# A change to a kernel

A Trainium2 kernel in raw Bass. Each change is traced through the code before it is run; then its result is given, and at the end why.

## The inputs

From the reference program:

~~~python
kernel_name = 'mk_decoder_postln_d2_seqx_r8_3e023a'
~~~

The reference program's inputs, by name, type and shape:

~~~text
x: float32 [4, 512, 128]
ctx_1024: float32 [4, 77, 128]
L0_attn_ln_gamma: float32 [128]
L0_attn_ln_beta: float32 [128]
L0_attn_Wq: float32 [128, 1024]
L0_attn_Wk: float32 [128, 1024]
L0_attn_Wv: float32 [128, 1024]
L0_attn_Wo: float32 [1024, 128]
L0_xattn_Wq: float32 [128, 1024]
L0_xattn_bq: float32 [1024]
L0_xattn_Wk: float32 [128, 1024]
L0_xattn_bk: float32 [1024]
L0_xattn_Wv: float32 [128, 1024]
L0_xattn_bv: float32 [1024]
L0_xattn_Wo: float32 [1024, 128]
L0_xattn_bo: float32 [128]
L0_xattn_ln_gamma: float32 [128]
L0_xattn_ln_beta: float32 [128]
L0_ffn_router_w: float32 [8, 128]
L0_ffn_w1: float32 [8, 512, 128]
L0_ffn_b1: float32 [8, 512]
L0_ffn_w2: float32 [8, 128, 512]
L0_ffn_b2: float32 [8, 128]
L1_attn_Wq: float32 [128, 1024]
L1_attn_Wk: float32 [128, 1024]
L1_attn_Wv: float32 [128, 1024]
L1_attn_Wg: float32 [128, 1024]
L1_attn_Wa: float32 [128, 16]
L1_attn_ba: float32 [16]
L1_attn_Wo: float32 [1024, 128]
L1_attn_gn_w: float32 [1024]
L1_attn_gn_b: float32 [1024]
L1_xattn_Wq: float32 [128, 512]
L1_xattn_Wk: float32 [128, 512]
L1_xattn_Wv: float32 [128, 512]
L1_xattn_Wo: float32 [512, 128]
L1_xattn_bo: float32 [128]
L1_ffn_Wr: float32 [128, 8]
L1_ffn_br: float32 [8]
L1_ffn_W1: float32 [8, 128, 256]
L1_ffn_b1: float32 [8, 256]
L1_ffn_W2: float32 [8, 256, 128]
L1_ffn_b2: float32 [8, 128]
~~~

## The kernel

This version passes the check below. Parts that the changes do not touch are left out, as marked.

~~~python
from contextlib import ExitStack
import concourse.bass as bass
from concourse import mybir
P = 128
ALU = mybir.AluOpType
ACT = mybir.ActivationFunctionType
AX = mybir.AxisListType.X
F32 = mybir.dt.float32
BF16 = mybir.dt.bfloat16
U32 = mybir.dt.uint32
F32R = mybir.dt.float32r
NB = 4
S = 512
NT = S // P
D = 128
DH = 64
C = 77
H = 16
NPAIR = H // 2
HX1 = 8
E = 8
FT0 = 4
FT1 = 2
EPS = 1e-5
UNITS = H * NT
# ... lines 26 to 35 stand in the diff
PW = H * C + P - C + 1
COLS = {}
_n = 0
for _name, _w in (("ln_g", 1), ("ln_b", 1), ("bq", 8), ("bk", 8), ("bv", 8), ("bo0", 1),
                  ("gn_w", 8), ("gn_b", 8), ("bo1", 1)):
    COLS[_name] = (_n, _n + _w)
    _n += _w
NCOLS = _n
# ... lines 44 to 51 stand in the diff
    with ExitStack() as ctx:
        def sb(name, shape, dt=F32):
            return ctx.enter_context(nc.sbuf_tensor(name, shape, dt))
        sems = {}
        def sem(name):
            if name not in sems:
                sems[name] = ctx.enter_context(nc.semaphore(name))
            return sems[name]
        bank = [ctx.enter_context(nc.psum_tensor(f"bank{i}", [P, S], F32)) for i in range(8)]
        x_all = sb("x_all", [P, NB * NT, D])
        xT_all = sb("xT_all", [P, NB, S])
        yT = sb("yT", [P, S])
        res = sb("res", [P, NT, D])
# ... lines 65 to 67 left out
        W0 = sb("W0", [P, 8192])
# ... lines 69 to 74 left out
        mask = sb("mask", [P, S], BF16)
        ident_b = sb("ident_b", [P, P], BF16)
        sel = sb("sel", [P, H], BF16)
# ... lines 78 to 81 left out
        rt = sb("rt", [P, 12, 4, 8])
        ri = sb("ri", [P, 4, 8], U32)
        work = sb("work", [P, WORK])
        gat = sb("gat", [P, 2 * NT * 2 * D])
        oh = sb("oh", [P, NB * NT * 2 * E])
        rk = sb("rk", [P, NB * NT * 2])
        ef = sb("ef", [P, NB * NT * 2])
# ... lines 89 to 100 stand in the diff
            return cols[:, COLS[name][0] + i:COLS[name][0] + i + 1]
        def const(name, src=cst, start=0):
            a, b = CONSTS[name]
            return src[:, a - start:b - start]
        ident = const("ident")
        upto = const("upto")
        after = const("after")
        block = const("block")
        iota = const("iota")
        def carve(at, n, count=1):
            return [work[:, at + i * n:at + (i + 1) * n] for i in range(count)], at + n * count
# ... lines 112 to 120 left out
        (kdB,), a = carve(0, NPAIR * NB * 2 * C)
        (vcB,), a = carve(a, NB * H * DH)
        (ptB,), a = carve(a, H * S)
        pB, a = carve(a, PW, 3)
        q_at = a = (max(a, end_a) + 7) // 8 * 8
        (qTB,), a = carve(a, NPAIR * S)
# ... lines 127 to 140 stand in the diff
        vD, a = carve(0, NT * S, 2)
        qTD, a = carve(a, S, 2)
        kTD, a = carve(a, S, 2)
# ... lines 144 to 163 left out
        def v3(ap, n):
            return ap.rearrange("p (n k) -> p n k", n=n)
        wqA, wkA, wvA, woA = (W0[:, i * 1024:(i + 1) * 1024] for i in range(4))
        wqB, wkB, wvB, woB = (W1[:, i * 1024:(i + 1) * 1024] for i in range(4))
        wM = [W0[:, i * WIDE:(i + 1) * WIDE] for i in range(NW)]
# ... lines 169 to 171 left out
        Q, K, V_, GATE = range(4)
        D_SPLITS = [(V_, 0), (Q, 0), (K, 0), (GATE, 0), (V_, 1), (Q, 1), (K, 1), (GATE, 1)]
        wqE, wkE, wvE, woE = (W0[:, i * 512:(i + 1) * 512] for i in range(4))
        ctxT = sb("ctxT", [P, NB * C])
        def out_w(ph):
            return {0: woA, 1: woB, 3: woD, 4: woE}[ph]
        def o_slot(w, p):
            if w // NB == 3:
                s = (8 * (w % NB) + p) % 12
                return OT[:, s, :] if s < 8 else oxD[s - 8]
# ... lines 182 to 194 stand in the diff
                if 0 <= k < 5:
                    for s in range(2 * k, 2 * k + 2):
                        tail(w0 + b, s)
        def tail_steps(w):
            if w // NB in (1, 4) and w % NB < NB - 1:
                return (0, 2, 4, 6, 8)
            return TAIL[(w + 1) // NB]
        V_STEPS = ((49, 51, 57, 59), (17, 19, 25, 27))
        def yn(w):
            return w if w < PC else w - NB
        def out_pieces(w):
            return 4 if w < NB - 1 else 1
        y_ready, yT_ready, yt_ready = sem("y_ready"), sem("yT_ready"), sem("yt_ready")
        x_ready, xTp_ready, xT_ready = sem("x_ready"), sem("xTp_ready"), sem("xT_ready")
        dve_chain, act_chain, pool_chain = sem("dve_chain"), sem("act_chain"), sem("pool_chain")
        dma_in = {k: sem("dma_" + k) for k in ("x0", "x", "small", "masks", "late", "woA",
                                               "A", "B", "D", "E", "zero", "out")}
# ... lines 212 to 221 stand in the diff
            for name, value in ENDS[ph - 1]:
                eng.wait_ge(sem(name), value)
        def per_pair(a, m_, b):
            n = NT * m_["k"]
            return a[:, b * n:(b + 1) * n].rearrange("p (t k) -> p t k", t=NT)
# ... lines 227 to 229 left out
        def pair(m_, b, t, k):
            i = (b * NT + t) * m_["k"] + k
            return slice(i, i + 1)
        def gathered(m_, b, t, k):
            i = ((b % (4 // m_["k"])) * NT + t) * m_["k"] + k
            return gat[:, i * D:(i + 1) * D]
        owner = {}
        where = {}
# ... lines 238 to 251 left out
        def _(sp):
            sp.dma_start(x_all[:, 0:4, :], T["x"][0].rearrange("(t p) d -> p t d", p=P)).then_inc(dma_in["x0"], 16)
            for i, n in ((0, "L0_attn_Wq"), (2, "L0_attn_Wv")):
                sp.dma_start(W0[:, i * 1024:(i + 1) * 1024], T[n]).then_inc(dma_in["A"], 16)
            for b in range(1, NB):
                sp.dma_start(x_all[:, 4 * b:4 * b + 4, :], T["x"][b].rearrange("(t p) d -> p t d", p=P))\
                    .then_inc(dma_in["x"], 16)
            sp.dma_start(v3(woA, 8), T["L0_attn_Wo"].rearrange("(n p) d -> p n d", p=P)).then_inc(dma_in["woA"], 16)
            sp.dma_start(rows[:, :], T["rows"].partition_broadcast(P)).then_inc(dma_in["late"], 16)
            sp.dma_start(rw[:, :], T["narrow"]).then_inc(dma_in["late"], 16)
            sp.dma_start(ctxT[:, :], T["ctxT"]).then_inc(dma_in["B"], 16)
            for i, n in enumerate(("L0_xattn_Wq", "L0_xattn_Wk", "L0_xattn_Wv")):
# ... lines 264 to 289 stand in the diff
            sp.dma_start(v3(woD, 8), T["L1_attn_Wo"].rearrange("(n p) d -> p n d", p=P)).then_inc(dma_in["D"], 16)
            moe_weights(MOE[2])
            enter(sp, 3)
            for i, n in enumerate(("L1_xattn_Wq", "L1_xattn_Wk", "L1_xattn_Wv")):
                sp.dma_start(W0[:, i * 512:(i + 1) * 512], T[n]).then_inc(dma_in["E"], 16)
            sp.dma_start(v3(woE, 4), T["L1_xattn_Wo"].rearrange("(n p) d -> p n d", p=P)).then_inc(dma_in["E"], 16)
            moe_weights(MOE[5])
            for b in range(NB):
                sp.wait_ge(x_ready, PF + b + 1)
                sp.dma_start(T["out"][b].rearrange("(t p) d -> p t d", p=P), x_all[:, 4 * b:4 * b + 4, :])\
                    .then_inc(dma_in["out"], 16)
            sp.wait_ge(dma_in["out"], 16 * NB)
        @block_ctx.tensor
        def _(pe):
            mm = nc.tensor.matmul
            def tail(w, s, last=False):
                ph = w // NB
                at = tail_steps(w)
                k, pieces = s - at[0], out_pieces(w)
                if 0 <= k < pieces and ph in (0, 1, 3, 4):
# ... lines 310 to 316 left out
                    if k == pieces - 1:
                        m.then_inc(y_ready, 1)
                if s == at[1]:
                    pe.wait_ge(yT_ready, yn(w) + 1)
                    out = take_next(pe, ("yt", w), sem("sum_done"), yn(w) + 1)
# ... lines 322 to 471 left out
            def cross(ph):
                c = CROSS[ph]
                n, w0 = c["n"], c["w0"]
# ... lines 475 to 497 left out
            def moe_logits(m_, b):
                n, r = m_["n"], m_["r"]
                pe.wait_ge(xT_ready, m_["w0"] - NB + b + 1)
                out = take_next(pe, (n + "lg", b), sem("M_lg"), m_["b0"] + b + 1)
                for t in range(NT):
                    m = mm(out[:, t * E:(t + 1) * E], xT_all[:, b, t * P:(t + 1) * P], rw[:, r * E:(r + 1) * E],
                           start=True, stop=True)
                m.then_inc(sem("M_lgp"), 1)
            def moe_prefix(m_, b):
                pe.wait_ge(sem("M_oh"), m_["b0"] + b + 1)
                out = take_next(pe, (m_["n"] + "pre", b), sem("M_prer"), m_["b0"] + b + 1)
                n = NT * E
                mm(out[:, 0:n], upto, msum[:, :], start=True, stop=True)
                mm(out[:, n:2 * n], upto, msum[:, :], start=True, stop=False)
# ... lines 512 to 527 stand in the diff
                pe.wait_ge(sem("M_h"), J + 1)
                out = take(pe, 3 + J % 2, sem("M_y"), J + 1)
                for f in range(ft):
                    m = mm(out[:, 0:D], hTM[J % 3][:, f * P:(f + 1) * P], wM[J % NW][:, (ft + f) * P:(ft + f + 1) * P],
                           start=(f == 0), stop=(f == ft - 1))
# ... lines 533 to 553 stand in the diff
                for t in range(NT):
                    m = mm(out[:, t * H:(t + 1) * H], xT_all[:, b, t * P:(t + 1) * P], rw[:, 16:32], start=True, stop=True)
                m.then_inc(sem("d_al"), 1)
            def d_sums(b):
# ... lines 558 to 564 left out
                mm(out[:, 64:128], after, spD[3], start=True, stop=True).then_inc(sem("d_lcp"), 1)
# ... lines 566 to 569 left out
            def d_v(b, hf, t):
# ... lines 571 to 573 left out
                r, at = slice(t * P, (t + 1) * P), V_ * 1024 + hf * S
                mm(out[:, :], xh_D[b % 2][:, r], wD_high[:, at:at + S], start=True, stop=False)
                mm(out[:, :], xl_D[b % 2][:, r], wD_high[:, at:at + S], start=False, stop=False)
                mm(out[:, :], xh_D[b % 2][:, r], W1_low[:, at:at + S], start=False, stop=True).then_inc(sem("d_vp"), 1)
# ... lines 578 to 625 left out
            def d_out(g):
# ... lines 627 to 631 left out
                for c in range(NT):
# ... lines 633 to 635 left out
                    for hh in range(2):
                        at = hh * S + c * P
# ... lines 638 to 641 left out
            def d_mean(k, i):
                pe.wait_ge(sem("d_gs"), 2 * k + i + 1)
                out = take_next(pe, ("d_gn", 2 * k + i), sem("d_gr"), 2 * k + i + 1)
                src = gnD[0][:, 4 * (k % 2):4 * (k % 2) + 4] if i == 0 else gnD[2][:, 0:4]
# ... lines 646 to 705 left out
        def _(act):
            A = nc.scalar.activation
            chain = [0]
            def link(ins):
                chain[0] += 1
                ins.then_inc(act_chain, 1)
                act.wait_ge(act_chain, chain[0])
            def tail(w, s):
                ph, b = w // NB, w % NB
                at = tail_steps(w)
                if s == at[0] + out_pieces(w) - 1:
                    act.wait_ge(y_ready, yn(w) + 1)
                    if w:
                        act.wait_ge(yt_ready, yn(w))
                    src = where["y", w]
                    if ph in (1, 4):
                        A(yT[:, :], src[:, :], ACT.Identity, bias=col("bo0" if ph == 1 else "bo1")).then_inc(yT_ready, 1)
                    else:
                        A(yT[:, :], src[:, :], ACT.Copy).then_inc(yT_ready, 1)
                if s == at[4]:
                    keep_xT(w)
# ... lines 727 to 813 left out
            def cross_q(c, b):
# ... lines 815 to 817 left out
                for p in range(np_):
                    k = np_ * b + p
                    act.wait_ge(sem(n + "_qp"), k + 1)
                    src = where[n + "q", k][:, :]
# ... lines 822 to 833 left out
            def cross_o(c, b):
                n, np_ = c["n"], c["np"]
                act.wait_ge(y_ready, yn(c["w0"]) + b)
                for p in range(np_):
                    k = np_ * b + p
                    act.wait_ge(sem(n + "_pv"), k + 1)
                    src = where[n + "o", k][:, :]
# ... lines 841 to 856 left out
            def cross(ph):
                c = CROSS[ph]
                n, w0 = c["n"], c["w0"]
# ... lines 860 to 881 left out
            def moe_exp(m_, b):
                n = m_["n"]
                act.wait_ge(sem("M_d"), m_["b0"] + b + 1)
                if n == "C":
                    A(lnv[:, 4, :], lnv[:, 3, :], ACT.Exp).then_inc(sem("M_e"), 1)
                else:
                    A(rt[:, 2, :, :], rt[:, 1, :, :], ACT.Exp).then_inc(sem("M_e"), 1)
# ... lines 889 to 908 stand in the diff
                link(A(spD[2], spD[1], ACT.Exp, scale=-1.0))
                A(spD[2], spD[2], ACT.Ln, bias=1.0).then_inc(sem("d_ln"), 1)
            def d_kdec(b):
# ... lines 912 to 914 left out
                A(kdecD[b % 2], lcD[b % 2][:, 64:128], ACT.Exp, scale=-1.0).then_inc(sem("d_kdec"), 1)
            def d_v(b, hf, t):
# ... lines 917 to 920 left out
                A(v3(vD[hf], NT)[:, t, :], where["d_v", n][:, :], ACT.Copy).then_inc(sem("d_vs"), 1)
            def d_decays(g):
# ... lines 923 to 927 left out
                A(elD[g % 3], bank[0][:, :], ACT.Exp, scale=-1.0).then_inc(sem("d_el"), 1)
# ... lines 929 to 939 left out
            def d_tanh(g, i):
                src = where["d_p", g, i][:, :]
# ... lines 942 to 1014 left out
        def _(dve):
            V = nc.vector
            chain = [0]
            def link(ins):
                chain[0] += 1
                ins.then_inc(dve_chain, 1)
                dve.wait_ge(dve_chain, chain[0])
            def ln_stats(src):
                for t in range(NT):
                    i = V.bn_stats(bn[:, t, :], src[:, t, :])
                link(i)
                for t in range(NT):
                    i = V.bn_aggr(mv[:, t, :], bn[:, t, :])
                link(i)
                link(V.tensor_scalar(lnv[:, 0, :], mv[:, :, 1], EPS, None, ALU.add))
# ... lines 1030 to 1036 left out
            def ln_rstd():
                rsqrt(lnv[:, 0, :], lnv[:, 2, :], lnv[:, 1, :])
            def ln_apply(src, dst, rstd=True):
                if rstd:
                    ln_rstd()
                for t in range(NT):
                    i = V.tensor_scalar(dst[:, t, :], src[:, t, :], mv[:, t, 0:1], lnv[:, 1, t:t + 1],
                                        ALU.subtract, ALU.mult)
                return i
            def tail(w, s):
                ph, b = w // NB, w % NB
                at = tail_steps(w)
                x = x_all[:, 4 * b:4 * b + 4, :]
                if s == at[1]:
                    dve.wait_ge(yt_ready, yn(w) + 1)
                    V.tensor_tensor(res[:, :, :], x, v3(where["yt", w][:, :], NT), ALU.add).then_inc(sem("sum_done"), 1)
                    if not spread_norm(w):
                        dve.wait_ge(sem("sum_done"), yn(w) + 1)
                        ln_stats(res)
                if spread_norm(w):
                    if s == at[1] + 1:
                        dve.wait_ge(sem("sum_done"), yn(w) + 1)
# ... lines 1059 to 1065 stand in the diff
                        ln_apply(res, res).then_inc(sem("B_own"), 1)
                    if s == at[3]:
                        dve.wait_ge(sem("B_sum2"), b + 1)
                        ln_stats(res)
                        ln_apply(res, x).then_inc(x_ready, 1)
                elif s == at[2]:
                    ln_apply(res, x).then_inc(x_ready, 1)
            def split_rows(src, n, dst, read):
                link(V.tensor_copy(dst[0:n, :], src))
                V.tensor_tensor(spl_r[0:n, :], src, dst[0:n, :], ALU.subtract).then_inc(sem(read[0]), 1)
# ... lines 1076 to 1093 left out
            ln_apply(x_all[:, 0:4, :], v3(xn, NT)).then_inc(sem("a_xn"), 1)
# ... lines 1095 to 1097 left out
            V.tensor_copy(sel[:, :], const("sel", masks_in, NKEPT))
            V.tensor_copy(mask[:, :], const("mask", masks_in, NKEPT)).then_inc(consts_ready, 1)
# ... lines 1100 to 1118 left out
            def cross_k(c):
# ... lines 1120 to 1122 left out
                for p in range(c["np"]):
                    dve.wait_ge(sem(n + "_kp"), p + 1)
                    src = where[n + "k", p]
# ... lines 1126 to 1157 left out
            def cross(ph):
                c = CROSS[ph]
                n, w0 = c["n"], c["w0"]
# ... lines 1161 to 1185 left out
            def moe_route1(m_, b):
# ... lines 1187 to 1189 left out
                src = v3(where[n + "lg", b][:, 0:4 * E], 4)
                if n == "C":
                    V.tensor_copy(lg, src).then_inc(sem("M_lg"), 1)
                    dve.wait_ge(sem("M_lg"), m_["b0"] + b + 1)
# ... lines 1194 to 1203 left out
                    V.tensor_tensor(lg, src, br, ALU.add).then_inc(sem("M_lg"), 1)
                    dve.wait_ge(sem("M_lg"), m_["b0"] + b + 1)
                    link(V.tensor_reduce(rt[:, 3, :, 0], lg, AX, ALU.max))
                    V.tensor_tensor(rt[:, 1, :, :], lg, bc(rt[:, 3, :, 0:1]), ALU.subtract).then_inc(sem("M_d"), 1)
            def moe_chosen(m_, b):
                K = m_["k"]
# ... lines 1210 to 1218 left out
            def moe_route2(m_, b):
                dve.wait_ge(sem("M_e"), m_["b0"] + b + 1)
# ... lines 1221 to 1238 left out
            def moe_rank(m_, b):
                K, n = m_["k"], NT * E
                dve.wait_ge(sem("M_pre"), m_["b0"] + b + 1)
                src = where[m_["n"] + "pre", b]
# ... lines 1243 to 1321 stand in the diff
                dve.wait_ge(x_ready, m_["w0"] + b)
                dve.wait_ge(sem(f"M_g{b}"), 16 * NT * 2 + 16 * NT * (m_["b0"] // NB))
                for k in range(m_["k"]):
                    for t in range(NT):
                        i = V.scalar_tensor_tensor(out=res[:, t, :], in0=gathered(m_, b, t, k), scalar=w[:, t, k:k + 1],
                                                   in1=(res if k else x)[:, t, :], op0=ALU.mult, op1=ALU.add)
                    if k == m_["k"] - 1:
                        i.then_inc(sem("M_cb"), 1)
                        dve.wait_ge(sem("M_cb"), m_["b0"] + b + 1)
                    else:
                        link(i)
                ln_stats(res)
                ln_apply(res, x).then_inc(x_ready, 1)
            def d_split_x(b):
                dve.wait_ge(xT_ready, PC + b + 1)
# ... lines 1337 to 1343 left out
            def d_z(b):
                dve.wait_ge(sem("d_al"), b + 1)
                ba = rows[:, ROWS["ba"][0]:ROWS["ba"][1]].unsqueeze(1).to_broadcast([P, NT, H])
                V.tensor_tensor(v3(spD[0], NT), v3(where["d_al", b][:, 0:64], NT), ba, ALU.add).then_inc(sem("d_z"), 1)
# ... lines 1348 to 1354 left out
            def d_lsel(b):
                dve.wait_ge(sem("d_LT"), b + 1)
                split_rows(where["d_LT", b][0:H, :], H, lsel_b[b % 2], ("d_LTr", b + 1)).then_inc(sem("d_lsel"), 1)
# ... lines 1358 to 1507 left out
        def _(pool):
            G = nc.gpsimd
            chain = [0]
            def link(ins):
                chain[0] += 1
# ... lines 1513 to 1519 stand in the diff
                    .then_inc(sem("a_n"), 1)
            def tail(w, s):
                b = w % NB
                if w // NB == 1 and s == tail_steps(w)[2]:
                    pool.wait_ge(sem("B_own"), b + 1)
                    g, bb = (rows[:, ROWS[k][0]:ROWS[k][1]].unsqueeze(1).to_broadcast([P, NT, D]) for k in ("xg", "xb"))
                    link(G.tensor_tensor(res[:, :, :], res[:, :, :], g, ALU.mult))
                    link(G.tensor_tensor(res[:, :, :], res[:, :, :], bb, ALU.add))
                    G.tensor_tensor(res[:, :, :], res[:, :, :], x_all[:, 4 * b:4 * b + 4, :], ALU.add)\
                        .then_inc(sem("B_sum2"), 1)
            def cross(ph):
# ... lines 1531 to 1539 left out
                G.memset(kd[DH:P, 0:c["np"], :, 0, :], 0.0).then_inc(sem(n + "_zero"), 1)
                if ph == 1:
                    enter(pool, ph)
                G.memset(vcB[DH:P, :], 0.0).then_inc(sem(n + "_zero"), 1)
# ... lines 1544 to 1547 left out
                hs = 2 * c["np"]
                for u in range(NB * NT + 3):
                    if 1 <= u < NB * NT + 1:
                        pool.wait_ge(sem(n + "_r"), u)
                        i = (u - 1) % 3
                        p = v3(pB[i][:, 0:hs * C], hs)
# ... lines 1554 to 1598 stand in the diff
                for i in range(2):
                    z = G.memset(stD[i], 0.0)
                z.then_inc(sem("d_zero"), 1)
# ... lines 1602 to 1608 stand in the diff
                    G.tensor_tensor(qeD[g % 3], qTD[g % 2], elD[g % 3], ALU.mult).then_inc(sem("d_qe"), 1)
            cross(1)
            moe(2)
# ... lines 1612 to 1614 left out
def kernel(**inputs):
# ... lines 1616 to 1618 left out
    I = {k: np.asarray(v) for k, v in inputs.items()}
# ... lines 1620 to 1631 left out
        return np.concatenate([a, b, c, np.broadcast_to(b2, (P, E, D))], axis=2)
# ... lines 1633 to 1639 left out
    arrays["narrow"] = np.concatenate([I["L0_ffn_router_w"].T, I["L1_ffn_Wr"], I["L1_attn_Wa"]], axis=1)
    i = np.arange(P)
    c = np.zeros((P, NCONSTS), np.float32)
    c[:, 0:128] = np.eye(P)
    c[:, 128:256] = i[:, None] <= i[None, :]
    c[:, 256:384] = i[:, None] > i[None, :]
# ... lines 1646 to 1653 stand in the diff
    arrays["consts"] = c
    nc = bacc.Bacc("TRN2", target_bir_lowering=False, num_devices=1)
    T = {}
    feed = {}
    for k, a in arrays.items():
# ... lines 1659 to 1666 stand in the diff
    return r.results[0]["out_0"]
~~~

## The check

Each version is built for the chip and then run in the instruction-level simulator with its race detector on. The run must end, and the outputs must be finite and agree with the reference within bounds. A version can fail by a data race, a semaphore race, a deadlock, NaN or inf, wrong values, a read of memory that it has not written, or a refusal by the build. The simulator fills memory that was never written with NaN and refuses most reads of bytes that still belong to an earlier tile.

## Change 1, to the kernel above

~~~diff
--- before.py
+++ after.py
@@ -26,10 +26,13 @@
 PB, PC, PD, PE_, PF = 4, 8, 12, 16, 20
 WORKS = 24
 WORK = 25376
-CAP = 2048
-TILES0 = (2 * NB * S + E * (P - 1)) // P
-TILES1 = (NB * S + E * (P - 1)) // P
-XS_ROWS = (E - 1) * CAP + TILES0 * P
+NG = 3
+CAPS = (NG * S, (NB - NG) * S)
+def tile_bound(k):
+    return [(k * c + E * (P - 1)) // P for c in CAPS]
+TILES0, TILES1 = tile_bound(2), tile_bound(1)
+XS_ROWS = [(E - 1) * c + n * P for c, n in zip(CAPS, TILES0)]
+NX = 6
 NW = 7
 WIDE = FT0 * 2 * P + FT0 + P
 WIDE1 = FT1 * 2 * P + FT1 + P
@@ -44,8 +47,7 @@
 ROWS = {"xg": (0, 128), "xb": (128, 256), "ba": (256, 272), "br": (272, 280)}
 NROWS = 280
 CONSTS = {"ident": (0, 128), "upto": (128, 256), "after": (256, 384), "block": (384, 512), "iota": (512, 520),
-          "tri": (520, 584), "tile": (584, 584 + TILES0), "slot": (584 + TILES0, 584 + 2 * TILES0),
-          "sel": (662, 678), "mask": (678, 1190)}
+          "tri": (520, 584), "tile": (584, 615), "slot": (615, 646), "sel": (662, 678), "mask": (678, 1190)}
 NCONSTS = 1190
 NKEPT = 662
 def decoder(nc, T):
@@ -89,12 +91,12 @@
         wk = sb("wk", [P, NB * NT * 2])
         s1 = sb("s1", [P, NB * NT * 2], U32)
         s2 = sb("s2", [P, NB * NT * 2], U32)
-        run = sb("run", [P, (NB * NT + 1) * E])
+        run = sb("run", [P, (NB * NT + 2) * E])
         msum = sb("msum", [P, NT * E])
         am = sb("am", [P, NT * E])
         tm = sb("tm", [P, NT * 2 * E])
-        em = sb("em", [P, TILES0], mybir.dt.int32)
-        xi = sb("xi", [P, TILES0], U32)
+        em = sb("em", [P, sum(TILES0)], mybir.dt.int32)
+        xi = sb("xi", [P, sum(TILES0)], U32)
         ctu = sb("ctu", [P, E], U32)
         HALF = (slice(0, DH), slice(DH, P))
         def col(name, i=0):
@@ -127,14 +129,14 @@
         statB, a = carve(a, 16, 6)
         assert a <= WORK, a
         masks_in = work[:, end_a + 8:end_a + 8 + NCONSTS - NKEPT]
-        xgM, a = carve(q_at, D, 3)
-        xTM, a = carve(a, P, 2)
+        xgM, a = carve(q_at, D, NX)
+        xTM, a = carve(a, P, 3)
         hTM, a = carve(a, FT0 * P, 3)
         yM, a = carve(a, D, 3)
-        (cmp1,), a = carve(a, TILES0 * E)
-        (cmp2,), a = carve(a, TILES0 * E)
-        (tm2,), a = carve(a, NB * NT * 2 * E)
-        (ej, bj, row), a = carve(a, TILES0 + 1, 3)
+        (cmp1,), a = carve(a, TILES0[0] * E)
+        (cmp2,), a = carve(a, TILES0[0] * E)
+        (tm2,), a = carve(a, NG * NT * 2 * E)
+        (ej, bj, row), a = carve(a, TILES0[0] + 1, 3)
         (s2f,), a = carve(a, NB * NT * 2)
         (cf, cum, b8), a = carve(a, E, 3)
         assert a <= q_at + NPAIR * S, a
@@ -182,13 +184,21 @@
             return OT[:, p, :]
         CROSS = {1: dict(n="B", w0=PB, np=NPAIR, wq=wqB, wk=wkB, wv=wvB, bias=True),
                  4: dict(n="E", w0=PE_, np=HX1 // 2, wq=wqE, wk=wkE, wv=wvE, bias=False)}
-        MOE = {2: dict(n="C", w0=PC, ft=FT0, k=2, tiles=TILES0, j0=0, b0=0, r=0, func=ACT.Gelu, w="wC", wide=WIDE),
-               5: dict(n="F", w0=PF, ft=FT1, k=1, tiles=TILES1, j0=TILES0, b0=NB, r=1, func=ACT.Relu, w="wF",
+        MOE = {2: dict(n="C", w0=PC, ft=FT0, k=2, tiles=TILES0, j0=0, b0=0, g0=0, r=0, func=ACT.Gelu, w="wC", wide=WIDE),
+               5: dict(n="F", w0=PF, ft=FT1, k=1, tiles=TILES1, j0=sum(TILES0), b0=NB, g0=2, r=1, func=ACT.Relu, w="wF",
                        wide=WIDE1)}
-        TAIL = {0: (11, 16, 19, 19, 26), 1: (1, 3, 4, 5, 11), 2: (0, 1, 2, 3, 4), 3: (6, 7, 8, 8, 9),
-                4: (1, 3, 4, 5, 8), 5: (0, 1, 2, 2, 3)}
+        STEPS = {2: (13, 14, 15, 16, 17, 18, 19), 5: (7, 8, 9, 11, 12, 13, 14)}
+        POOL_STEPS = {2: (8, 21, 41), 5: (0, 15, 99)}
+        def group(b):
+            return b // NG
+        def run_at(b):
+            return ((NT * b + b // NG) * E)
+        def last_tile(m_, g):
+            return m_["j0"] + sum(m_["tiles"][:g + 1])
+        TAIL = {0: (11, 16, 19, 19, 26), 1: (1, 3, 4, 5, 11), 2: (0, 1, 5, 8, 12), 3: (6, 7, 8, 8, 9),
+                4: (1, 3, 4, 5, 8), 5: (0, 1, 4, 4, 6)}
         def spread_norm(w):
-            return (w + 1) // NB == 0
+            return (w + 1) // NB in (0, 2, 5)
         def cross_tail(tail, w0, u):
             for b in range(NB - 1):
                 k = u - 4 * b - 6
@@ -212,10 +222,10 @@
         consts_ready = sem("consts_ready")
         def loaded(eng, what, n=1):
             eng.wait_ge(dma_in[what], 16 * n)
-        DMA_COUNT = {"x": 3, "small": 2, "late": 2, "A": 3, "B": 5, "D": 5, "E": 4, "zero": 10}
+        DMA_COUNT = {"x": 3, "small": 2, "late": 2, "A": 3, "B": 5, "D": 5, "E": 4, "zero": 11}
         ENDS = {0: [("a_pv", 32), ("a_o", 32)],
                 1: [("B_s", 16)],
-                2: [(f"M_ys{i}", 16 * len(range(i, TILES0, 3))) for i in range(3)],
+                2: [(f"M_ys{i}", 16 * len(range(i, sum(TILES0), 3))) for i in range(3)],
                 3: [("y_ready", 11), ("d_og", 32)],
                 4: [("E_s", 16)]}
         def enter(eng, ph):
@@ -264,26 +274,33 @@
                 sp.dma_start(W1[:, i * 1024:(i + 1) * 1024], T[n]).then_inc(dma_in["B"], 16)
             sp.dma_start(v3(woB, 8), T["L0_xattn_Wo"].rearrange("(n p) d -> p n d", p=P)).then_inc(dma_in["B"], 16)
             sp.wait_ge(sem("zeroed"), 1)
-            zeros = T["xs"].rearrange("(p n) d -> p (n d)", p=P)
-            wide = XS_ROWS // P * D
-            for i in range(0, wide, 2048):
-                n = min(2048, wide - i)
-                sp.dma_start(zeros[:, i:i + n], gat[:, 0:n]).then_inc(dma_in["zero"], 16)
-            def moe_put(J):
+            for g in range(2):
+                zeros = T[f"xs{g}"].rearrange("(p n) d -> p (n d)", p=P)
+                wide = XS_ROWS[g] // P * D
+                for i in range(0, wide, 2048):
+                    n = min(2048, wide - i)
+                    sp.dma_start(zeros[:, i:i + n], gat[:, 0:n]).then_inc(dma_in["zero"], 16)
+            def moe_put(m_, j):
+                J = m_["j0"] + j
                 sp.wait_ge(sem("M_y"), J + 1)
-                j = J % TILES0
-                sp.dma_start(T["ys"][j * P:(j + 1) * P, :], yM[J % 3]).then_inc(sem(f"M_ys{J % 3}"), 16)
+                g = j // m_["tiles"][0]
+                i = j - g * m_["tiles"][0]
+                sp.dma_start(T[f"ys{g}"][i * P:(i + 1) * P, :], yM[J % 3]).then_inc(sem(f"M_ys{J % 3}"), 16)
             def moe_weights(m_):
-                sp.wait_ge(sem("M_map"), m_["b0"] // NB + 1)
-                for j in range(m_["tiles"]):
+                n = sum(m_["tiles"])
+                for j in range(n):
                     J = m_["j0"] + j
+                    if j == 0:
+                        sp.wait_ge(sem("M_map"), m_["g0"] + 1)
+                    if j == m_["tiles"][0]:
+                        sp.wait_ge(sem("M_map"), m_["g0"] + 2)
                     e = sp.value_load(em[0:1, j:j + 1], min_val=0, max_val=E - 1)
                     if j >= NW:
-                        moe_put(J - NW)
+                        moe_put(m_, j - NW)
                     sp.dma_start(wM[J % NW][:, 0:m_["wide"]], T[m_["w"]][:, bass.ds(e, 1), :])\
                         .then_inc(sem(f"M_w{J % NW}"), 16)
-                for j in range(m_["tiles"] - NW, m_["tiles"]):
-                    moe_put(m_["j0"] + j)
+                for j in range(n - NW, n):
+                    moe_put(m_, j)
             sp.wait_ge(y_ready, 8)
             for i, n in enumerate(("L1_attn_Wq", "L1_attn_Wk", "L1_attn_Wv", "L1_attn_Wg")):
                 sp.dma_start(W1[:, i * 1024:(i + 1) * 1024], T[n]).then_inc(dma_in["D"], 16)
@@ -512,16 +529,16 @@
                 mm(out[:, n:2 * n], after, msum[:, :], start=False, stop=True).then_inc(sem("M_pre"), 1)
             def moe_turn(m_, j):
                 J = m_["j0"] + j
-                pe.wait_ge(sem(f"M_x{J % 3}"), 16 * (J // 3 + 1))
+                pe.wait_ge(sem(f"M_x{J % NX}"), 16 * (J // NX + 1))
                 out = take_next(pe, ("moe_x", J), sem("M_xT"), J + 1)
-                nc.tensor.transpose(out[:, 0:P], xgM[J % 3], ident).then_inc(sem("M_xtp"), 1)
+                nc.tensor.transpose(out[:, 0:P], xgM[J % NX], ident).then_inc(sem("M_xtp"), 1)
             def moe_h(m_, j):
                 J = m_["j0"] + j
                 pe.wait_ge(sem(f"M_w{J % NW}"), 16 * (J // NW + 1))
                 pe.wait_ge(sem("M_xT"), J + 1)
                 out = take(pe, J % 3, sem("M_h"), J + 1)
                 for f in range(m_["ft"]):
-                    m = mm(out[:, f * P:(f + 1) * P], wM[J % NW][:, f * P:(f + 1) * P], xTM[J % 2], start=True, stop=True)
+                    m = mm(out[:, f * P:(f + 1) * P], wM[J % NW][:, f * P:(f + 1) * P], xTM[J % 3], start=True, stop=True)
                 m.then_inc(sem("M_hp"), 1)
             def moe_y(m_, j):
                 J, ft = m_["j0"] + j, m_["ft"]
@@ -533,21 +550,23 @@
                 m.then_inc(sem("M_yp"), 1)
             def moe(ph):
                 m_ = MOE[ph]
+                w, at = m_["w0"] - 1, STEPS[ph]
                 moe_logits(m_, 2)
-                tail(m_["w0"] - 1, 0)
                 moe_prefix(m_, 2)
-                for s in range(1, 5):
-                    tail(m_["w0"] - 1, s)
-                moe_logits(m_, 3)
-                moe_prefix(m_, 3)
-                n = m_["tiles"]
-                for j in range(n + 3):
+                tail(w, 0)
+                n = sum(m_["tiles"])
+                for j in range(n + 4):
                     if j < n:
                         moe_turn(m_, j)
-                    if 1 <= j <= n:
-                        moe_h(m_, j - 1)
-                    if j >= 3:
-                        moe_y(m_, j - 3)
+                    tail(w, j + 1)
+                    if j == at[0]:
+                        moe_logits(m_, 3)
+                    if j == at[3]:
+                        moe_prefix(m_, 3)
+                    if 2 <= j < n + 2:
+                        moe_h(m_, j - 2)
+                    if j >= 4:
+                        moe_y(m_, j - 4)
             def d_alpha(b):
                 pe.wait_ge(xT_ready, PC + b + 1)
                 out = take_next(pe, ("d_al", b), sem("d_z"), b + 1)
@@ -889,20 +908,25 @@
             def moe(ph):
                 m_ = MOE[ph]
                 ft = m_["ft"]
+                w, at = m_["w0"] - 1, STEPS[ph]
                 moe_exp(m_, 2)
-                for s in range(5):
-                    tail(m_["w0"] - 1, s)
-                moe_exp(m_, 3)
+                tail(w, 0)
                 enter(act, ph)
-                for j in range(m_["tiles"]):
-                    J = m_["j0"] + j
+                n = sum(m_["tiles"])
+                for j in range(n + 2):
+                    tail(w, j + 1)
+                    if j == at[1]:
+                        moe_exp(m_, 3)
+                    if j < 2:
+                        continue
+                    J = m_["j0"] + j - 2
                     act.wait_ge(sem("M_hp"), J + 1)
                     if J >= 3:
                         act.wait_ge(sem("M_yp"), J - 2)
                     for f in range(ft):
-                        at = 2 * ft * P + f
+                        to = 2 * ft * P + f
                         i = A(hTM[J % 3][:, f * P:(f + 1) * P], bank[J % 3][:, f * P:(f + 1) * P], m_["func"],
-                              bias=wM[J % NW][:, at:at + 1])
+                              bias=wM[J % NW][:, to:to + 1])
                     i.then_inc(sem("M_h"), 1)
             def d_softplus(b):
                 act.wait_ge(sem("d_az"), b + 1)
@@ -1059,7 +1083,16 @@
                         ln_stats(res)
                     if s == at[1] + 2:
                         ln_rstd()
-                    if s == at[2]:
+                    if s == at[2] and ph != 1:
+                        ln_apply(res, x, rstd=False).then_inc(x_ready, 1)
+                    if s == at[2] and ph == 1:
+                        ln_apply(res, res, rstd=False).then_inc(sem("B_own"), 1)
+                    if ph == 1 and s == at[3]:
+                        dve.wait_ge(sem("B_sum2"), b + 1)
+                        ln_stats(res)
+                    if ph == 1 and s == at[3] + 1:
+                        ln_rstd()
+                    if ph == 1 and s == at[3] + 2:
                         ln_apply(res, x, rstd=False).then_inc(x_ready, 1)
                 elif ph == 1:
                     if s == at[2]:
@@ -1243,79 +1276,95 @@
                 if b == 0:
                     dve.wait_ge(sem("zeroed"), 2)
                 for t in range(NT):
-                    at = (NT * b + t) * E
+                    at = run_at(b) + t * E
                     link(V.tensor_tensor(run[:, at + E:at + 2 * E], run[:, at:at + E], src[:, n + t * E:n + (t + 1) * E], ALU.add))
-                V.tensor_tensor(am[:, :], src[:, 0:n], run[:, b * n:(b + 1) * n], ALU.add).then_inc(sem("M_prer"), 1)
+                V.tensor_tensor(am[:, :], src[:, 0:n], run[:, run_at(b):run_at(b) + n], ALU.add).then_inc(sem("M_prer"), 1)
                 dve.wait_ge(sem("M_prer"), m_["b0"] + b + 1)
                 own = tm[:, 0:n * K].rearrange("p (t k e) -> p t k e", t=NT, k=K)
                 link(V.tensor_tensor(own, one_hot(m_, b), v3(am[:, :], NT).unsqueeze(2).to_broadcast([P, NT, K, E]), ALU.mult))
                 link(V.tensor_reduce(per_pair(rk, m_, b), own, AX, ALU.add))
                 to = tm[:, 0:NT * K].rearrange("p (t k) -> p t k", t=NT)
-                link(V.scalar_tensor_tensor(out=to, in0=per_pair(ef, m_, b), scalar=float(CAP), in1=per_pair(rk, m_, b),
+                link(V.scalar_tensor_tensor(out=to, in0=per_pair(ef, m_, b), scalar=float(CAPS[group(b)]), in1=per_pair(rk, m_, b),
                                             op0=ALU.mult, op1=ALU.add))
                 V.tensor_scalar(per_pair(s1, m_, b), to, -1.0, None, ALU.add).then_inc(sem("M_idx"), 1)
-            def moe_map(m_):
-                K, n = m_["k"], m_["tiles"]
-                link(V.tensor_scalar(ctu[:, :], run[:, NB * NT * E:], float(P - 1), None, ALU.add))
+            def moe_map(m_, g):
+                n = m_["tiles"][g]
+                j0 = g * m_["tiles"][0]
+                total = run_at(NG * (g + 1)) - E if g == 0 else run_at(NB)
+                link(V.tensor_scalar(ctu[:, :], run[:, total:total + E], float(P - 1), None, ALU.add))
                 link(V.tensor_scalar(ctu[:, :], ctu[:, :], 7, None, ALU.logical_shift_right))
                 link(V.tensor_copy(cf, ctu[:, :]))
                 t88 = tm2[:, 0:E * E].rearrange("p (i j) -> p i j", i=E)
                 link(V.tensor_tensor(t88, cf.unsqueeze(1).to_broadcast([P, E, E]), v3(const("tri"), E), ALU.mult))
                 link(V.tensor_reduce(cum, t88, AX, ALU.add))
-                past = v3(cmp1, TILES0)[:, 0:n, 0:E - 1]
-                count = v3(cmp2, TILES0)[:, 0:n, 0:E - 1]
+                past = v3(cmp1, TILES0[0])[:, 0:n, 0:E - 1]
+                count = v3(cmp2, TILES0[0])[:, 0:n, 0:E - 1]
                 shape = [P, n, E - 1]
                 link(V.tensor_tensor(past, cum[:, 0:E - 1].unsqueeze(1).to_broadcast(shape),
                                      const("tile")[:, 0:n].unsqueeze(2).to_broadcast(shape), ALU.is_le))
                 link(V.tensor_reduce(ej[:, 0:n], past, AX, ALU.add))
-                V.tensor_copy(em[:, 0:n], ej[:, 0:n]).then_inc(sem("M_map"), 1)
+                V.tensor_copy(em[:, j0:j0 + n], ej[:, 0:n]).then_inc(sem("M_map"), 1)
                 link(V.tensor_tensor(count, past, cf[:, 0:E - 1].unsqueeze(1).to_broadcast(shape), ALU.mult))
                 link(V.tensor_reduce(bj[:, 0:n], count, AX, ALU.add))
-                link(V.scalar_tensor_tensor(out=row[:, 0:n], in0=ej[:, 0:n], scalar=float(CAP // P), in1=bj[:, 0:n],
+                link(V.scalar_tensor_tensor(out=row[:, 0:n], in0=ej[:, 0:n], scalar=float(CAPS[g] // P), in1=bj[:, 0:n],
                                             op0=ALU.mult, op1=ALU.subtract))
-                V.scalar_tensor_tensor(out=xi[:, 0:n], in0=row[:, 0:n], scalar=float(P), in1=const("slot")[:, 0:n],
+                V.scalar_tensor_tensor(out=xi[:, j0:j0 + n], in0=row[:, 0:n], scalar=float(P), in1=const("slot")[:, 0:n],
                                        op0=ALU.mult, op1=ALU.add).then_inc(sem("M_xi"), 1)
+            def moe_places(m_, g):
+                K = m_["k"]
+                first = g * NG * NT * K
+                every = (NB - NG if g else NG) * NT * K
                 link(V.tensor_tensor(b8, cum, cf, ALU.subtract))
-                every = NB * NT * K
                 own = v3(tm2[:, 0:every * E], every)
-                link(V.tensor_tensor(own, v3(oh[:, 0:every * E], every), b8.unsqueeze(1).to_broadcast([P, every, E]), ALU.mult))
+                link(V.tensor_tensor(own, v3(oh[:, first * E:(first + every) * E], every),
+                                     b8.unsqueeze(1).to_broadcast([P, every, E]), ALU.mult))
                 link(V.tensor_reduce(s2f[:, 0:every], own, AX, ALU.add))
-                link(V.scalar_tensor_tensor(out=s2f[:, 0:every], in0=s2f[:, 0:every], scalar=float(P), in1=rk[:, 0:every],
-                                            op0=ALU.mult, op1=ALU.add))
-                V.tensor_scalar(s2[:, 0:every], s2f[:, 0:every], -1.0, None, ALU.add).then_inc(sem("M_gi"), 1)
+                link(V.scalar_tensor_tensor(out=s2f[:, 0:every], in0=s2f[:, 0:every], scalar=float(P),
+                                            in1=rk[:, first:first + every], op0=ALU.mult, op1=ALU.add))
+                V.tensor_scalar(s2[:, first:first + every], s2f[:, 0:every], -1.0, None, ALU.add)\
+                    .then_inc(sem("M_gi"), 1)
             def moe(ph):
                 m_ = MOE[ph]
-                n, ft = m_["tiles"], m_["ft"]
+                w, at = m_["w0"] - 1, STEPS[ph]
+                n, ft = sum(m_["tiles"]), m_["ft"]
                 moe_rank(m_, 1)
                 moe_route1(m_, 2)
                 moe_route2(m_, 2)
-                for s in range(3):
-                    tail(m_["w0"] - 1, s)
                 moe_rank(m_, 2)
-                for s in range(3, 5):
-                    tail(m_["w0"] - 1, s)
-                moe_route1(m_, 3)
-                moe_route2(m_, 3)
-                moe_rank(m_, 3)
                 enter(dve, ph)
-                moe_map(m_)
-                for j in range(n + 3):
+                moe_map(m_, 0)
+                moe_places(m_, 0)
+                for j in range(n + 4):
                     J = m_["j0"] + j
                     if j < n:
                         dve.wait_ge(sem("M_xtp"), J + 1)
-                        if J >= 2:
-                            dve.wait_ge(sem("M_hp"), J - 1)
-                        V.tensor_copy(xTM[J % 2], where["moe_x", J][:, 0:P]).then_inc(sem("M_xT"), 1)
-                    if j >= 3:
-                        i = J - 3
-                        at = 2 * ft * P + ft
+                        if J >= 3:
+                            dve.wait_ge(sem("M_hp"), J - 2)
+                        V.tensor_copy(xTM[J % 3], where["moe_x", J][:, 0:P]).then_inc(sem("M_xT"), 1)
+                    if j >= 4:
+                        i = J - 4
+                        to = 2 * ft * P + ft
                         dve.wait_ge(sem("M_yp"), i + 1)
                         if i >= 3:
                             dve.wait_ge(sem(f"M_ys{i % 3}"), 16 * (i // 3))
-                        V.tensor_tensor(yM[i % 3], bank[3 + i % 2][:, 0:D], wM[i % NW][:, at:at + D], ALU.add)\
+                        V.tensor_tensor(yM[i % 3], bank[3 + i % 2][:, 0:D], wM[i % NW][:, to:to + D], ALU.add)\
                             .then_inc(sem("M_y"), 1)
-                for b in range(1 if ph == 2 else NB):
-                    close_x(m_, b)
+                    tail(w, j + 1)
+                    if j == at[1]:
+                        moe_route1(m_, 3)
+                    if j == at[2]:
+                        moe_route2(m_, 3)
+                    if j == at[4]:
+                        moe_rank(m_, 3)
+                    if j == at[5]:
+                        moe_map(m_, 1)
+                    if j == at[6]:
+                        moe_places(m_, 1)
+                    if ph == 2 and j == n:
+                        close_x(m_, 0)
+                if ph == 5:
+                    for b in range(NB):
+                        close_x(m_, b)
             def close_x(m_, b):
                 x = x_all[:, 4 * b:4 * b + 4, :]
                 w = per_pair(wk, m_, b)
@@ -1513,7 +1562,8 @@
                 ins.then_inc(pool_chain, 1)
                 pool.wait_ge(pool_chain, chain[0])
             G.memset(gat[:, :], 0.0).then_inc(sem("zeroed"), 1)
-            G.memset(run[:, 0:E], 0.0).then_inc(sem("zeroed"), 1)
+            G.memset(run[:, run_at(0):run_at(0) + E], 0.0)
+            G.memset(run[:, run_at(NG):run_at(NG) + E], 0.0).then_inc(sem("zeroed"), 1)
             for u in range(NB * UNITS):
                 pool.wait_ge(sem("a_r"), u + 1)
                 G.tensor_tensor(pA[u % 5], pA[u % 5], rsum[1][:, u % 8:u % 8 + 1].to_broadcast([P, S]), ALU.mult)\
@@ -1554,45 +1604,63 @@
                         G.tensor_tensor(p, p, statB[3 + i][:, 0:hs].unsqueeze(2).to_broadcast([P, hs, C]), ALU.mult)\
                             .then_inc(sem(n + "_n"), 1)
                     cross_tail(tail, c["w0"], u)
-                    if u == 15:
-                        moe_scatter(MOE[ph + 1], 0)
-            def moe_scatter(m_, b):
-                pool.wait_ge(sem("M_idx"), m_["b0"] + b + 1)
-                if m_["b0"] + b == 0:
+                    if 15 <= u < 19:
+                        moe_scatter(MOE[ph + 1], 0, u - 15)
+            def moe_scatter(m_, b, t):
+                if t == 0:
+                    pool.wait_ge(sem("M_idx"), m_["b0"] + b + 1)
+                if m_["b0"] + b + t == 0:
                     loaded(pool, "zero", DMA_COUNT["zero"])
-                for t in range(NT):
-                    for k in range(m_["k"]):
-                        G.indirect_dma_start(T["xs"], bass.IndirectOffsetOnAxis(s1[:, pair(m_, b, t, k)], 0),
-                                             x_all[:, 4 * b + t, :], None).then_inc(sem("M_sc"), 16)
-            def moe_gather(m_, b):
-                if b >= 4 // m_["k"]:
-                    pool.wait_ge(sem("M_cb"), m_["b0"] + b - 1)
-                for t in range(NT):
-                    for k in range(m_["k"]):
-                        G.indirect_dma_start(gathered(m_, b, t, k), None, T["ys"],
-                                             bass.IndirectOffsetOnAxis(s2[:, pair(m_, b, t, k)], 0))\
-                            .then_inc(sem(f"M_g{b}"), 16)
+                for k in range(m_["k"]):
+                    G.indirect_dma_start(T[f"xs{group(b)}"], bass.IndirectOffsetOnAxis(s1[:, pair(m_, b, t, k)], 0),
+                                         x_all[:, 4 * b + t, :], None).then_inc(sem("M_sc"), 16)
+            def moe_gather(m_, b, t):
+                if t == 0:
+                    g = group(b)
+                    pool.wait_ge(sem("M_gi"), m_["g0"] + g + 1)
+                    for i in range(3):
+                        pool.wait_ge(sem(f"M_ys{i}"), 16 * len(range(i, last_tile(m_, g), 3)))
+                    if b >= 4 // m_["k"]:
+                        pool.wait_ge(sem("M_cb"), m_["b0"] + b - 1)
+                for k in range(m_["k"]):
+                    G.indirect_dma_start(gathered(m_, b, t, k), None, T[f"ys{group(b)}"],
+                                         bass.IndirectOffsetOnAxis(s2[:, pair(m_, b, t, k)], 0))\
+                        .then_inc(sem(f"M_g{b}"), 16)
             def moe(ph):
                 m_ = MOE[ph]
-                moe_scatter(m_, 1)
-                for s in range(5):
-                    tail(m_["w0"] - 1, s)
-                moe_scatter(m_, 2)
-                moe_scatter(m_, 3)
+                own, put, get = POOL_STEPS[ph]
+                K, done = m_["k"], 2 * NB * NT * (m_["b0"] // NB)
+                for b in (1, 2):
+                    for t in range(NT):
+                        moe_scatter(m_, b, t)
                 enter(pool, ph)
-                pool.wait_ge(sem("M_xi"), m_["b0"] // NB + 1)
-                pool.wait_ge(sem("M_sc"), 16 * NB * NT * (2 + m_["b0"] // NB))
-                for j in range(m_["tiles"]):
+                n = sum(m_["tiles"])
+                for j in range(n):
                     J = m_["j0"] + j
-                    if J >= 3:
-                        pool.wait_ge(sem("M_xtp"), J - 2)
-                    G.indirect_dma_start(xgM[J % 3], None, T["xs"], bass.IndirectOffsetOnAxis(xi[:, j:j + 1], 0))\
-                        .then_inc(sem(f"M_x{J % 3}"), 16)
-                pool.wait_ge(sem("M_gi"), m_["b0"] // NB + 1)
-                for i in range(3):
-                    pool.wait_ge(sem(f"M_ys{i}"), 16 * len(range(i, m_["j0"] + m_["tiles"], 3)))
-                for b in range(2 if ph == 2 else NB):
-                    moe_gather(m_, b)
+                    if j == 0:
+                        pool.wait_ge(sem("M_xi"), m_["g0"] + 1)
+                        pool.wait_ge(sem("M_sc"), 16 * (done + NG * NT * K))
+                    if j == m_["tiles"][0]:
+                        pool.wait_ge(sem("M_xi"), m_["g0"] + 2)
+                        pool.wait_ge(sem("M_sc"), 16 * (done + NB * NT * K))
+                    if J >= NX:
+                        pool.wait_ge(sem("M_xtp"), J - NX + 1)
+                    rows_of = T["xs0" if j < m_["tiles"][0] else "xs1"]
+                    G.indirect_dma_start(xgM[J % NX], None, rows_of, bass.IndirectOffsetOnAxis(xi[:, j:j + 1], 0))\
+                        .then_inc(sem(f"M_x{J % NX}"), 16)
+                    if j == own:
+                        tail(m_["w0"] - 1, tail_steps(m_["w0"] - 1)[2])
+                    if put <= j < put + NT:
+                        moe_scatter(m_, 3, j - put)
+                    if get <= j < get + NT:
+                        moe_gather(m_, 0, j - get)
+                if ph == 2:
+                    for t in range(NT):
+                        moe_gather(m_, 1, t)
+                else:
+                    for b in range(NB):
+                        for t in range(NT):
+                            moe_gather(m_, b, t)
             def phase_d():
                 enter(pool, 3)
                 G.memset(lselD, 0.0)
@@ -1602,7 +1670,8 @@
                 for g in range(32):
                     pool.wait_ge(sem("d_silu"), 2 * g + 1)
                     if g in (1, 5):
-                        moe_gather(MOE[2], 2 + g // 5)
+                        for t in range(NT):
+                            moe_gather(MOE[2], 2 + g // 5, t)
                     pool.wait_ge(sem("d_el"), g + 1)
                     if g >= 3:
                         pool.wait_ge(sem("d_pv"), g - 2)
@@ -1646,8 +1715,8 @@
     c[:, 384:512] = (i[:, None] // DH == i[None, :] // DH) * (1.0 / DH)
     c[:, 512:520] = np.arange(E)
     c[:, 520:584] = (np.arange(E)[None, :] <= np.arange(E)[:, None]).reshape(1, E * E)
-    c[:, 584:584 + TILES0] = np.arange(TILES0)
-    c[:, 584 + TILES0:584 + 2 * TILES0] = P * np.arange(TILES0)[None, :] + i[:, None]
+    c[:, 584:615] = np.arange(TILES0[0])
+    c[:, 615:646] = P * np.arange(TILES0[0])[None, :] + i[:, None]
     for h in range(H):
         c[[h, 32 + h, 64 + h], CONSTS["sel"][0] + h] = 1.0
     c[:, CONSTS["mask"][0]:CONSTS["mask"][1]] = np.tile((i[:, None] > i[None, :]) * 1e30, (1, NT))
@@ -1659,8 +1728,9 @@
         a = np.ascontiguousarray(a)
         feed[f"in_{k}"] = a
         T[k] = nc.dram_tensor(f"in_{k}", a.shape, mybir.dt.from_np(a.dtype), kind="ExternalInput").ap()
-    T["xs"] = nc.dram_tensor("xs", (XS_ROWS, D), F32, kind="Internal").ap()
-    T["ys"] = nc.dram_tensor("ys", (TILES0 * P, D), F32, kind="Internal").ap()
+    for g in range(2):
+        T[f"xs{g}"] = nc.dram_tensor(f"xs{g}", (XS_ROWS[g], D), F32, kind="Internal").ap()
+        T[f"ys{g}"] = nc.dram_tensor(f"ys{g}", (TILES0[g] * P, D), F32, kind="Internal").ap()
     T["out"] = nc.dram_tensor("out_0", (NB, S, D), F32, kind="ExternalOutput").ap()
     decoder(nc, T)
     r = run_bass_kernel_spmd(nc, [feed], core_ids=[0])
~~~

### Trace

1. Hunks in order.
- Constants: two token groups (batches 0..2, batch 3), with CAPS, TILES0, TILES1 and XS_ROWS as pairs, and NX=6.
- CONSTS "tile" and "slot" get fixed columns. `run`, `em` and `xi` are resized.
- Carve: xgM has 6 slots and xTM 3; cmp1, cmp2, tm2 and ej/bj/row change size.
- MOE gains g0; STEPS, POOL_STEPS and TAIL[2]/TAIL[5] are set; spread_norm is widened.
- "zero" count is 11, and ENDS[2] uses the sum.
- SP: two xs zeroings, moe_put per group, M_map waits at two tiles.
- PE moe: prefix precedes the tail, and the tail is spread over the tile loop. ACT moe likewise.
- DVE: tail is split; rank, map and places work per group; the loop is interleaved.
- Pool: two `run` memsets, scatter and gather per t, group waits.
- Host: tile constants, and xs0/xs1/ys0/ys1.

2. Sizes.
- CAPS=(1536,512).
- TILES0=(4088//128, 2040//128)=(31,15), sum 46. TILES1=(19,11), sum 30.
- XS_ROWS = 10752+3968=14720 and 3584+1920=5504, which are 115 and 43 rows per partition.
- Widths 14720 and 5504 in pieces of 2048 give 8+3=11, matching "zero": 11.
- "tile" 584:615 and "slot" 615:646 hold 31 each.

The carve from q_at is 768+384+1536+384+496+192+96+32+24=3912 words, within the asserted 4096. tm2 holds 192, and moe_places with g=0 needs 24*8=192. No size fault here.

3. Does `run` keep the two groups apart? run_at(b) gives 0, 32, 64, 104. Batch 2 writes up to 64+24+16=104, so its total sits at 96:104, and `run_at(NG*(g+1)) - E` = 96 reads it. Batch 3 starts from 104:112, zeroed by the second memset, and ends with its total at 136:144, where run_at(4)=136; the buffer has 144. Only the second memset increments "zeroed" to 2. The GPSIMD engine is FIFO per Q7 core, so its completion covers the first. Phase 5 finds 0:8 and 104:112 still zero.

4. Can the pool's scatter counts be met early? For phase 2, `16 * (done + NG * NT * K)` = 384, and exactly 24 scatters have been issued (8 in cross, 16 here). Batch 3 goes at j=21..24, before the wait for 512 at j=31. For phase 5, done=32, the wait is 16*44=704, and batch 3 is issued at j=15..18, before j=19. No other increments can fill these counts.

5. Does the interleaved tail of w=7 deadlock? Steps are (0,1,5,8,12).
- DVE applies B_own at j=4 and waits B_sum2 at j=7.
- Pool reaches the tail at j=8 after `pool.wait_ge(sem("M_xtp"), J - NX + 1)` = 3, already met by PE turn 2, and B_own comes from DVE j=4.
- DVE releases x_ready at j=9; PE and ACT need it at s=12, j=11.
- Batch 3 then runs logits 13, route1 14, route2 15, prefix 16, rank 17, map 18, places 19.
- SP waits for the second M_map only at j=31, having put tiles 0..23. DVE at j=18 needs yM tile 11 put, which SP does at its j=18.

No cycle appears in the printed lines.

6. M_x, M_ys and xTM slots. A gather into slot J%6 waits for the transpose of J-6, so each M_x semaphore has one DMA in flight. DVE waits M_ys before it refills a yM slot: tile 33 waits 176, so put 30 is finished before put 33. The gather of batch 0 waits 11, 10 and 10 puts, which are exact. xTM with 3 slots waits M_hp ≥ J-2, meaning tile J-3 was used. These hold.

7. Expert weights share W0 with other weights. What orders their loads after the last readers of W0, now that M_map comes early? In phase 2, SP passes `sp.wait_ge(y_ready, 8)` before moe_weights(MOE[2]), and woB is in W1. So phase 2 is safe whatever M_map says.

8. Phase 5 has no y_ready wait. SP issues the woE load, then `moe_weights(MOE[5])`, whose first wait is `sp.wait_ge(sem("M_map"), m_["g0"] + 1)` = 3. Here woE = W0[:, 1536:2048] (fourth 512-slice). With WIDE = 1024+4+128 = 1156, wM[1] starts at 1156; with WIDE1 = 512+2+128 = 642 the DMA writes 1156:1798. The overlap with woE is 1536:1798. Slots go from J=46: 46%7=4, then 5, 6, 0, 1; so j=4 (J=50) writes wM[1]. moe_put first comes at j=7, so nothing but M_map ≥ 3 guards j=4.

9. Who reads woE last? PE `tail(19, 0)`: out_pieces(19)=1, ph=4, at[0]=0, `out_w(4)`=woE, so the whole output projection of batch 3 runs at s=0. cross_tail covers only b<3, so this read is in PE's moe(5). The new order there is moe_logits(m_,2), `moe_prefix(m_, 2)`, then `tail(w, 0)`.

10. Does M_map 3 imply that read? DVE reaches moe_map(m_,0) after rank(1), route1(2), route2(2), rank(2) and enter(dve,5). Its PE-side waits are M_lgp and M_pre of batch 2, both incremented before tail(19,0) in PE program order, and E_s ≥ 16, a phase-4 score count. ACT's moe_exp(2) precedes ACT's tail(w,0). So no printed wait in the chain requires y_ready 20. Before the change, DVE ran all of the tail plus rank 3 before the map, and PE ran tail 0 ahead of the prefix; both orderings are gone.

The DMA write to wM[1] and the matmul reading woE in 1536:1798 are unordered. The matmul bodies at 310-316 are left out, but out_w fixes their weight. In the likely timing the matmuls come first, so values may survive; the ordering is absent all the same.

11. The rest, briefly. spread_norm adds w=7 and w=19; mv and lnv are not overwritten by other DVE work between the steps. Phase 5 TAIL (0,1,4,4,6) ends at j=5, before logits at 7. Per-group em columns 31:46 are disjoint from those SP reads earlier. These close.

12. Weighing: slot sizes, counts and the loop order hold, and phase 2 is guarded by y_ready. The phase 5 weight load into W0 lost its order against the last woE projection. That fault is present on every schedule as a missing order, though the simulated values may be right. The forecast is a reported data race on W0 between the SP weight DMA and PE's output matmuls.

Verdict before the run: it fails with a data race (chance of passing: 14 in 100).

### Result

The version failed with a data race.

~~~text
RaceCondition: Single-core race (core 0)
WRITE(W0) without proper synchronization with prior op READ(W0) which is PE instruction #4564, but this WRITE is only synchronized with PE instructions through #4563. The current op is SDMA packets on HWDGE queue of SP (qSPDynamicHW) engines 0,1,2,3,4,5,6,7,8,9,10,11,12,13,14,15 (#130 on engine 0).
Prior Instruction I-8610 :  PE Matmult wait:S[M_lg]>=7 out=[dt.float32@bank7_set:[[512, 128], [1, 512]]] in=[dt.float32@OT_set:[[4096, 128], [1, 512]], dt.float32@W0_set+1536:[[8192, 128], [1, 128]]] start_tensor_calc=True stop_tensor_calc=False tile_size=(128, 128) tile_position=(0, 0) 
Current Instruction I-899 :  SP DMACopy out=[dt.float32@W0_set+1156:[[8192, 128], [1, 642]], R64[SP_bcreg0_lo:SP_bcreg0_hi]] in=[dt.float32@in_wF_set:R[SP_tmp_897][[5136, 128], [1, 642]], R64[SP_bcreg0_lo:SP_bcreg0_hi]] queue=qSPDynamicHW mode=Copy oob_is_err=True cce_op=AluOpType.bypass single_packet=False ant_dge_precooked=True  update:S[M_w1]+=16
~~~

## Trying a fix

Steps 8 to 10 found this: the write at W0+1156, 642 wide, on M_w1 is tile J=50, and the read at W0+1536 (I-8610, after M_lg 7) is batch 3's woE projection. SP needs y_ready 16, yn(19)+1, as phase 2 has y_ready 8.

~~~diff
--- before.py
+++ after.py
@@ -311,4 +311,5 @@
                 sp.dma_start(W0[:, i * 512:(i + 1) * 512], T[n]).then_inc(dma_in["E"], 16)
             sp.dma_start(v3(woE, 4), T["L1_xattn_Wo"].rearrange("(n p) d -> p n d", p=P)).then_inc(dma_in["E"], 16)
+            sp.wait_ge(y_ready, 16)
             moe_weights(MOE[5])
             for b in range(NB):
~~~

The final woE matmul raises y_ready to 16, after w=0..7 and w=12..19, so every phase 5 weight load follows it. PE reaches that matmul before any M_w wait of phase 5, and no printed wait before it needs these loads, so a cycle is unlikely. The wait counts every increment. What remains is a fault later in phase 5, or wrong values, that the race report hid. Chance of passing: 82 in 100.

The patched version passed the check.

The run confirms that `y_ready` 16 orders the woE read and brings no deadlock; the patched version was not run on a chip. It cures the fault, but adds more order than needed: the loads at j=0 to 3 use slots 4, 5, 6 and 0, which miss woE, and give up their possible overlap with the projection. A wait just before j=4's load would do.

## Why change 1 failed

The deciding rule is the message's: a write must be ordered after prior reads of its bytes. Before the change PE's `tail` stood ahead of `moe_prefix(m_, 2)`, and DVE ran its whole tail before the map, so `M_map` covered the projection. By the Trainium skill's TensorE page matmuls complete in program order, so the last one's increment covers them all. The skill's architecture page calls unsynced concurrent access a real hazard.

The trace in hindsight. The trace's forecast was right. Step 10 decided it, after steps 8 and 9 had found the overlap 1536 to 1798 and the last reader.

One false number stands in step 10: "requires y_ready 20". Since `yn` subtracts NB from w=8 on, the projection of w=19 brings `y_ready` to 16, the value that the patched version waits for.

Step 10's M_lgp wait and the matmul body in steps 9 and 10 rest on left-out lines. The message confirms the read of woE and the missing order. The patched version shows no further fault by this check, which supports steps 2 to 7 and 11 only for the simulator.

To carry over. When a change moves work past the point where a semaphore is raised, recheck every buffer reuse that leaned on that semaphore for order, here the W0 weight load behind `M_map`, by asking which reads the wait still covers.
